# A change to a kernel

A Trainium2 kernel in raw Bass. Each change is traced through the code before it is run; then its result is given, and at the end why.

## The inputs

The reference program's inputs, by name, type and shape:

~~~text
x: float32 [2500, 512]
src: int32 [40000]
dst: int32 [40000]
edge_type_10: int32 [40000]
edge_weight: float32 [40000]
L0_gnn_Wq: float32 [2, 512, 512]
L0_gnn_bq: float32 [2, 512]
L0_gnn_Wk: float32 [2, 512, 512]
L0_gnn_bk: float32 [2, 512]
L0_gnn_Wv: float32 [2, 512, 512]
L0_gnn_bv: float32 [2, 512]
L0_gnn_Ws: float32 [2, 512, 512]
L0_gnn_bs: float32 [2, 512]
L0_gnn_W1: float32 [512, 1024]
L0_gnn_b1: float32 [1024]
L0_gnn_W2: float32 [1024, 512]
L0_gnn_b2: float32 [512]
L0_gnn_ln_g: float32 [512]
L0_gnn_ln_b: float32 [512]
~~~

## The kernel

This version passes the check below. Parts that the changes do not touch are left out, as marked.

~~~python
import concourse.bass as bass
from concourse import mybir
from contextlib import ExitStack
F32 = mybir.dt.float32
F32R = mybir.dt.float32r
U8 = mybir.dt.uint8
I32 = mybir.dt.int32
ALU = mybir.AluOpType
ACT = mybir.ActivationFunctionType
AX = mybir.AxisListType
P = 128
NODES, EDGES, C, HEADS, LAYERS = 2500, 40000, 512, 8, 2
HID = 2 * C
D = C // HEADS
KC = C // P
# ... lines 16 to 18 left out
TPS = 2
SE = TPS * P
EDGE_ROWS = -(-EDGES // SE)
STEPS = EDGE_ROWS + BLOCKS - 1
TILES = STEPS * TPS
STEP_GROUPS = 2
TABLE = STEP_GROUPS * P
CHUNKS = P // HEADS
CT = TILES // CHUNKS
SLOTS = CT * P
HALF = 8
BODY = 2 * HALF
# ... lines 31 to 36 stand in the diff
AGG = C + HEADS
DVE_HEADS2 = 5
XS = 4
LOCALS = 4
BIASES = 4
KEY_BIAS = slice(96, 98)
NONE = 255
OUTS = 3
SIDE = 3 * KC + 1
PER_STEP = -(-OUTS * SIDE // HALF)
# ... lines 47 to 49 left out
assert STEPS % BODY == 0 and TILES % CHUNKS == 0 and STEPS + HALF <= TABLE
# ... lines 51 to 54 left out
class Phase:
# ... lines 56 to 59 left out
    def ps(self, name, shape):
        return self.stack.enter_context(self.nc.psum_tensor(f"{self.tag}_{name}", shape, F32))
# ... lines 62 to 67 left out
def chain(eng, sem):
    count = [0]
    def link(ins):
        count[0] += 1
        ins.then_inc(sem, 1)
        eng.wait_ge(sem, count[0])
    return link
def eight_values(nc, engine, row, n, largest):
    return nc.values_load_multi_w_load_instructions(
        row[0:1, bass.ds(n, HALF)], engines=[engine], min_val=0, max_val=largest,
        skip_runtime_bounds_check_because="made on the chip as the number of a block, below BLOCKS for every step")[1]
def build_constants(nc, k):
    with ExitStack() as stack:
        ph = Phase(nc, stack, "const")
# ... lines 82 to 84 left out
        with nc.Block() as block:
# ... lines 86 to 90 left out
            def _(dve):
                link = chain(dve, steps)
                nc.vector.memset(k.ones[:], 1.0)
# ... lines 94 to 106 left out
def first_keys(nc, k):
    with ExitStack() as stack:
        ph = Phase(nc, stack, "keys0")
# ... lines 110 to 114 left out
        xt = ph.sb("xt", [P, XS, 2, KC, P], F32R)
        k_out = ph.sb("k_out", [P, KS, C])
        raw = ph.sb("raw", [P, 2, KC, C])
        flat_xt = lambda b, part: xt[:, b % XS, part].rearrange("p c n -> p (c n)")
        matrices = (k.Wk, k.Wq, k.Wv, k.Ws)
        split_at = (w_k, k.wq, k.w_v, k.w_skip)
        bias_rows = (k.bq, k.bv, k.bs)
        half = lambda i: slice(i * KC // 2, (i + 1) * KC // 2)
# ... lines 123 to 129 left out
        before, steps_before = ph.sb("before", [P, BLOCKS, BLOCKS]), ph.sb("steps_before", [P, BLOCKS, BLOCKS])
# ... lines 131 to 150 left out
        xt_ps = [ph.ps(f"xt_ps{i}", [P, C]) for i in range(2)]
        out_ps = [ph.ps(f"out_ps{i}", [P, C]) for i in range(2)]
        big = ph.ps("big", [P, 3 * STEP_GROUPS * TPS * P])
        small = ph.ps("small", [P, 512])
# ... lines 155 to 160 left out
        turned, hi_ready, lo_ready, product, out_done = (ph.sem(n) for n in ("turned", "hi_ready", "lo_ready", "product", "out_done"))
# ... lines 162 to 176 left out
        with nc.Block() as block:
            @block.sync
            def _(sp):
# ... lines 180 to 187 left out
                for b in range(BLOCKS):
# ... lines 189 to 191 left out
                    if b == 8:
                        sp.wait_ge(rows_split, 1)
                        for i in range(len(bias_rows)):
                            sp.dma_start(k.bias[32 * i + 1:32 * i + 2, :].bitcast(F32), rows_lo[32 * i:32 * i + 1, :].bitcast(F32)
# ... lines 196 to 200 left out
                    sp.dma_start(k.xt_d[b * P:(b + 1) * P, :], xt[:, b % XS].rearrange("p a c n -> p (a c n)").bitcast(F32)
# ... lines 202 to 220 left out
            def _(pool):
                pool.wait_ge(w_hi, 1)
                nc.gpsimd.tensor_tensor(k.wq[1][:], raw[:, 1], k.wq[0][:].bitcast(F32), ALU.subtract).then_inc(w_lo, 1)
# ... lines 224 to 234 left out
            def _(pe):
# ... lines 236 to 281 left out
                last.then_inc(product, 1)
                for b in range(1, BLOCKS):
# ... lines 284 to 288 left out
                    key_product(b, range(KC), True, True).then_inc(product, 1)
                    if b == 1:
                        pe.wait_ge(counted, 1)
                        nc.tensor.matmul(small[:, 0:BLOCKS + 1], k.ones[:], count[:], start=True, stop=True).then_inc(summed, 1)
# ... lines 293 to 299 left out
            def _(act):
                def load_x(b):
                    act.dma_start(x[:, b % XS, :], k.x[b * P:(b + 1) * P, :]).then_inc(x_in[b % XS], 16)
                def high_part(b):
                    act.wait_ge(turned, b + 1)
                    if b >= XS:
                        act.wait_ge(product, b - XS + 1)
                        act.wait_ge(xt_stored[b % XS], 16 * (b // XS))
                    nc.scalar.activation(flat_xt(b, 0), xt_ps[b % 2][:], ACT.Copy).then_inc(hi_ready, 1)
                def weight_high(i):
                    act.wait_ge(raw_in[i], 16)
                    nc.scalar.activation(split_at[i][0][:], raw[:, i % 2], ACT.Copy).then_inc(w_hi, 1)
# ... lines 312 to 325 left out
                for i in range(2):
                    act.wait_ge(k_raw_in[i], 16)
                    nc.scalar.activation(w_k[0][:, half(i)], raw[:, 0, half(i)], ACT.Copy).then_inc(k_hi, 1)
# ... lines 329 to 349 left out
            def _(dve):
# ... lines 351 to 353 left out
                def low_part(b):
                    dve.wait_ge(hi_ready, b + 1)
                    v.tensor_tensor(flat_xt(b, 1), xt_ps[b % 2][:], flat_xt(b, 0).bitcast(F32), ALU.subtract).then_inc(lo_ready, 1)
                def take_keys(b):
# ... lines 358 to 362 left out
                    dve.wait_ge(product, b + 1)
                    v.tensor_tensor(k_out[:, u, :], out_ps[b % 2][:], bias_k[:], ALU.add).then_inc(out_done, 1)
                def low_rows():
                    dve.wait_ge(rows_hi, 1)
                    for i in range(len(bias_rows)):
                        at = slice(32 * i, 32 * i + 1)
                        last = v.tensor_tensor(rows_lo[at, :], rows_raw[at, :], k.bias[at, :].bitcast(F32), ALU.subtract)
                    last.then_inc(rows_split, 1)
                def count_below(first, stop):
                    for b in range(first, stop):
                        last = v.tensor_scalar(below[:, b, :], dst_f[:], float(b * P), 0.0, ALU.is_lt, ALU.add,
                                               accum_out=count[:, b:b + 1])
                    return last
                def sizes():
# ... lines 377 to 381 left out
                    link(v.tensor_scalar(stop_row[:], start[:, 1:], float(SE - 1), None, ALU.add))
# ... lines 383 to 385 left out
                    link(v.tensor_tensor(n_steps[:], stop_row[:], first_row[:], ALU.subtract))
                    link(v.tensor_tensor(passed[:], start[:, 1:], start[:, 0:BLOCKS], ALU.is_gt))
                    link(v.tensor_tensor(n_steps[:], n_steps[:], passed[:], ALU.mult))
                def ranks():
                    link(v.scalar_tensor_tensor(rank[:], n_steps[:], float(P), numbers, ALU.mult, ALU.subtract))
                    link(v.tensor_tensor(before[:], rank[:].unsqueeze(1).to_broadcast([P, BLOCKS, BLOCKS]),
                                         rank[:].unsqueeze(2).to_broadcast([P, BLOCKS, BLOCKS]), ALU.is_gt))
                    link(v.tensor_tensor(steps_before[:], before[:], n_steps[:].unsqueeze(1).to_broadcast([P, BLOCKS, BLOCKS]),
                                         ALU.mult))
                    link(v.tensor_reduce(steps_start[:], steps_before[:], AX.X, ALU.add))
                    link(v.tensor_tensor(steps_end[:], steps_start[:], n_steps[:], ALU.add))
                def blocks_of_steps():
                    v.tensor_copy(of_block[:, 0, :], numbers)
                    v.tensor_reduce(of_block[:, 1, :], before[:], AX.X, ALU.add)
                    v.tensor_tensor(of_block[:, 2, :], first_row[:], steps_start[:], ALU.subtract)
                    link(v.tensor_scalar(of_block[:, 3, :], numbers, float(P), float(-BLOCKS * P), ALU.mult, ALU.add))
                    for g in range(STEP_GROUPS):
                        last = v.tensor_scalar(step_no[:, g:g + 1], k.iota_col[:], float(g * P), None, ALU.add)
# ... lines 404 to 408 left out
                    link(v.tensor_tensor(active[:], active[:], begun[:], ALU.mult))
                def rows_of_steps():
                    for g in range(STEP_GROUPS):
                        last = v.tensor_tensor(picked[:, g], active[:, g].unsqueeze(1).to_broadcast([P, 4, BLOCKS]), of_block[:],
                                               ALU.mult)
                    link(last)
                    link(v.tensor_reduce(of_step[:].rearrange("p g i -> p (g i)"),
                                         picked[:].rearrange("p g i b -> p (g i) b"), AX.X, ALU.add))
                    link(v.tensor_tensor(row_no[:], of_step[:, :, 2], step_no[:], ALU.add))
                    link(v.tensor_scalar(row_no[:], row_no[:], float(EDGE_ROWS - 1), 0.0, ALU.min, ALU.max))
                    v.tensor_copy(row_i[:], row_no[:]).then_inc(rows_known, 1)
                    v.tensor_scalar(block_lo[:], of_step[:, :, 3], float(BLOCKS * P), None, ALU.add).then_inc(lo_known, 1)
                def order_of_blocks():
                    places = of_block[:, 1, :].unsqueeze(1).to_broadcast([P, BLOCKS, BLOCKS])
                    link(v.tensor_tensor(before[:], places, numbers.unsqueeze(2).to_broadcast([P, BLOCKS, BLOCKS]), ALU.is_equal))
                    link(v.tensor_tensor(before[:], before[:], numbers.unsqueeze(1).to_broadcast([P, BLOCKS, BLOCKS]), ALU.mult))
                    link(v.tensor_reduce(order[:], before[:], AX.X, ALU.add))
                    v.tensor_copy(k.order_row[:], order[0:1, :])
                def own_edges():
                    dve.wait_ge(edges_cast, 1)
                    dve.wait_ge(lo_known, 1)
                    for g in range(STEP_GROUPS):
                        last = v.tensor_scalar(local[:, g, :], sdst_f[:, g, :], block_lo[:, g:g + 1], None, ALU.subtract)
                    link(last)
                    link(v.tensor_scalar(inside[:], local[:], 0.0, None, ALU.is_ge))
                    link(v.scalar_tensor_tensor(inside[:], local[:], float(P), inside[:], ALU.is_lt, ALU.mult))
                def only_own(out, of, none):
                    link(v.scalar_tensor_tensor(out[:], of[:], float(-none), inside[:], ALU.add, ALU.mult))
                    return v.tensor_scalar(out[:], out[:], float(none), None, ALU.add)
# ... lines 438 to 459 left out
                def scale_starts():
                    v.tensor_scalar(fresh[:, 1:SLOTS], fresh[:, 1:SLOTS], -BIG, None, ALU.mult).then_inc(fresh_known, 1)
                def link_chunks():
# ... lines 463 to 470 left out
                    v.tensor_tensor(k.link_f[:, :, a], goes_on[:, :, a], whole_chunk[:, :, b], ALU.mult)
                    v.tensor_tensor(k.link_b[:, :, b], goes_on[:, :, a], whole_chunk[:, :, a], ALU.mult)
                    v.tensor_copy(k.seed_b[:, :, b], goes_on[:, :, a])
                    link(v.tensor_copy(k.seed_f[:], goes_on[:]))
                    for t in (k.link_f, k.link_b, k.seed_f, k.seed_b):
                        v.tensor_scalar(t[:], t[:], -1.0, BIG, ALU.add, ALU.mult)
                def weight_low(i):
                    dve.wait_ge(w_hi, i)
                    v.tensor_tensor(split_at[i][1][:], raw[:, i % 2], split_at[i][0][:].bitcast(F32), ALU.subtract)
                def between(b):
# ... lines 481 to 483 left out
                    elif b == 3:
                        blocks_of_steps()
                        rows_of_steps()
                    elif b == 4:
                        order_of_blocks()
                    elif b == 5:
                        low_rows()
                    elif b in (7, 8):
                        weight_low(b - 5)
                    elif b == 9:
                        own_edges()
                    elif b == 10:
                        local_numbers()
                        edge_keys()
                    elif b == 12:
                        take_tables()
                        spread_keys()
                    elif b == 16:
                        mark_starts()
                    elif b == 17:
                        scale_starts()
                    elif b == BLOCKS - 1:
# ... lines 506 to 510 left out
                for i in range(2):
                    dve.wait_ge(k_hi, i + 1)
                    v.tensor_tensor(w_k[1][:, half(i)], raw[:, 0, half(i)], w_k[0][:, half(i)].bitcast(F32),
                                    ALU.subtract).then_inc(k_lo, 1)
# ... lines 515 to 522 left out
def side_product(nc, out, xt, w, bias, ones, c, n):
    if c == KC:
        return nc.tensor.matmul(out, ones, bias, start=False, stop=True)
    a, b = ((0, 0), (0, 1), (1, 0))[n]
    return nc.tensor.matmul(out, xt[:, a, c, :], w[b][:, c, :], start=c == 0 and n == 0, stop=False)
def gather_rows(nc, k, pool, table, rows, sources, index, held, first_index, wait_index, asked, arrived, rows_used):
# ... lines 529 to 534 left out
    def gather_half(half, turn, times):
        wait_index(half, turn, times)
        for s in range(HALF):
# ... lines 538 to 541 left out
            for t in range(TPS):
                at = bass.IndirectOffsetOnAxis(ap=index[:, turn, s * TPS + t:s * TPS + t + 1], axis=0)
                nc.gpsimd.indirect_dma_start(rows[:, slot, t, :], None, table, at).then_inc(arrived[slot], 16)
# ... lines 545 to 549 left out
def score(nc, k, layer):
    with ExitStack() as stack:
        ph = Phase(nc, stack, f"score{layer}")
# ... lines 553 to 556 left out
        rows = in_work(RING * TPS * C).rearrange("p (r t n) -> p r t n", t=TPS, n=C)
        prod = in_work(PRODS * TPS * C).rearrange("p (r t n) -> p r t n", t=TPS, n=C)
        index = in_work(2 * HALF * TPS).bitcast(I32).rearrange("p (q n) -> p q n", q=2)
        later = layer > 0
        if later:
            with ExitStack() as early:
                early.enter_context(nc.sbuf_tensor("score_pad", [P, BLOCKS * 2 * C - 2 * KC * C], F32))
                w_raw = early.enter_context(nc.sbuf_tensor("score_w_raw", [P, 2, KC, C], F32))
        q = ph.sb("q", [P, BLOCKS * 2 * C], F32R)
        hot = ph.sb("hot", [P, 2, PAIR], F32R)
# ... lines 567 to 574 stand in the diff
        asked = ph.sem("asked")
        local_in = [ph.sem(f"local_in{i}") for i in range(LOCALS)]
        squared, hot_ready, q_ready = ph.sem("squared"), ph.sem("hot_ready"), ph.sem("q_ready")
        multiplied, dve_summed = ph.sem("multiplied"), ph.sem("dve_summed")
        xt_in = [ph.sem("xt_in0"), ph.sem("xt_in1")]
        base_in = ph.sem("base_in")
        q_product, q_high, q_split = ph.sem("q_product"), ph.sem("q_high"), ph.sem("q_split")
        v_product, v_done, v_stored = ph.sem("v_product"), ph.sem("v_done"), ph.sem("v_stored")
        skip_product, skip_done, skip_stored = ph.sem("skip_product"), ph.sem("skip_done"), ph.sem("skip_stored")
        if later:
# ... lines 585 to 587 left out
        LOOPS = STEPS // BODY
        FULL = (BLOCKS - 1) // 2
        PAIRS = HALF // HOT_STEPS
        assert FULL * 2 + 1 == BLOCKS - 1 and LOOPS == FULL + 2
        with nc.Block() as block:
            @block.gpsimd
            def _(pool):
                gather_rows(nc, k, pool, k.k_d, rows, k.src_t[:].rearrange("p s t -> p (s t)"), index, 1, first_index,
                            lambda half, turn, times: pool.wait_ge(index_ready, half + 1), asked, k.k_in, [multiplied])
            @block.sync
            def _(sp):
# ... lines 599 to 601 left out
                def first_node(place):
                    return sp.snap(sp.value_load(k.order_row[0:1, bass.ds(place, 1)], min_val=0, max_val=BLOCKS - 1) * P)
                def load_xt(node, u):
                    sp.dma_start(xt[:, u].rearrange("p a c n -> p (a c n)").bitcast(F32), k.xt_d[bass.ds(node, P), :]
                                 ).then_inc(xt_in[u], 16)
                def load_base(node):
                    sp.dma_start(skip[:], k.x[bass.ds(node, P), :]).then_inc(base_in, 16)
                def store_skip(half, place):
                    node = first_node(place)
                    sp.wait_ge(skip_done, half + 1)
                    sp.dma_start(k.skip_d[layer][bass.ds(node, P), :], skip[:]).then_inc(skip_stored, 16)
# ... lines 613 to 616 left out
                def run_half(half, q, skip_before, place, next_place, now_base):
# ... lines 618 to 621 left out
                    if now_base:
                        node = first_node(place)
# ... lines 624 to 630 left out
                    if place is not None:
                        node = first_node(place)
                        sp.wait_ge(v_done, half + 2)
                        sp.dma_start(k.v_d[bass.ds(node, P), :], v_out[:]).then_inc(v_stored, 16)
# ... lines 635 to 653 left out
                sp.wait_ge(v_done, 2)
                sp.dma_start(k.v_d[bass.ds(node, P), :], v_out[:]).then_inc(v_stored, 16)
# ... lines 656 to 658 left out
                        half = 2 * it + q
                        run_half(half, q, half, half + 1, half + 2, True)
                h = 2 * FULL
                run_half(h, 0, h, h + 1, 0, True)
                run_half(h + 1, 1, h + 1, 0, None, True)
                locals_of(h + 2, (0,))
                store_skip(h + 2, 0)
                locals_of(h + 2, (1, 2, 3))
                sp.wait_ge(v_stored, 16 * (BLOCKS + 1))
                sp.wait_ge(skip_stored, 16 * BLOCKS)
# ... lines 669 to 689 stand in the diff
                    for h in range(2):
                        half = 2 * it + h
                        u = 1 - h
                        items = {"all": range(OUTS * SIDE), "rest": range(SIDE, OUTS * SIDE), None: ()}[sides[h]]
                        places = eight_values(nc, mybir.EngineType.PE, k.place_row, HALF * half, BLOCKS - 1)
                        for s in range(HALF):
                            n = BODY * it + HALF * h + s
                            place = places[s]
                            if s % HOT_STEPS == 0:
# ... lines 699 to 721 stand in the diff
                    body(it, ("all", "all"))
                body(FULL, ("all", "rest"))
# ... lines 724 to 734 stand in the diff
                    nc.vector.tensor_reduce(
# ... lines 736 to 749 stand in the diff
                dve.sem_inc(dve_summed, PRODS + RING)
                dve.sem_inc(v_stored, 16)
                dve.sem_inc(v_done, 1)
                dve.sem_inc(skip_done, 1)
                def weight_low(i):
                    dve.wait_ge(w_hi, i + 1)
                    nc.vector.tensor_tensor(split_at[i][1][:], w_raw[:, i], split_at[i][0][:].bitcast(F32), ALU.subtract
                                            ).then_inc(w_lo, 1)
                def body(it, sides, last, weights=False):
                    for h in range(2):
                        half = 2 * it + h
                        n = BODY * it + HALF * h
                        ends = last and h == 1
# ... lines 763 to 769 stand in the diff
                            if s > 0:
                                add_up(n + s - 1, before, s - 1)
# ... lines 772 to 782 stand in the diff
                with dve.Fori(1, FULL) as it:
                    body(it, ((True, True), (True, True)), False)
                body(FULL, ((True, True), (True, False)), False)
# ... lines 786 to 798 stand in the diff
                                         ).then_inc(squared, 1)
                    act.wait_ge(squared, pair + 1)
                    nc.scalar.activation(hot[:, slot, :], hot[:, slot, :].bitcast(F32), ACT.Relu, bias=k.ones[:, 0:1], scale=-1.0
                                         ).then_inc(hot_ready, 1)
                def weight_high(i):
# ... lines 804 to 810 stand in the diff
                def body(it, sides, weights=False, ends=False):
                    for s in range(BODY):
                        half = 2 * it + s // HALF
# ... lines 814 to 827 stand in the diff
                    body(it, ((True, True), (True, True)))
                body(FULL, ((True, True), (False, True)))
                body(FULL + 1, ((False, False), (False, False)), False, True)
        ph.give_back()
def soften_collect(nc, k, layer):
    more = layer + 1 < LAYERS
    with ExitStack() as stack:
        ph = Phase(nc, stack, f"coll{layer}")
        seeds = [ph.sb(f"seeds{i}", [1, HEADS, CHUNKS]) for i in range(2)]
        carry = [ph.sb(f"carry{i}", [1, HEADS, CHUNKS]) for i in range(2)]
        carry_ch = [ph.sb(f"carry_ch{i}", [1, CHUNKS, HEADS]) for i in range(2)]
        carry_col = ph.sb("carry_col", [P, 2])
        rows = ph.sb("rows", [P, V_RING, TPS, C])
        TURNS = 2 * V_RING // HALF
        index = ph.sb("index", [P, TURNS, HALF * TPS], I32)
        hot = ph.sb("hot", [P, HOTS, HOT_STEPS * TPS, P])
# ... lines 844 to 852 left out
        if more:
# ... lines 854 to 858 left out
            xt = ph.sb("xt", [P, 2, 2, KC, P], F32R)
            x, skip = ph.sb("x", [P, C]), ph.sb("skip", [P, C])
            k_out = ph.sb("k_out", [P, 2, C])
            flat_xt = lambda u, part: xt[:, u, part].rearrange("p c n -> p (c n)")
            half_rows = lambda i: slice(i * KC // 2, (i + 1) * KC // 2)
            matrices, split_at = (k.Wk, k.Wq), (w_k, k.wq)
            bias_rows = (k.bq, k.bv, k.bs, k.bk)
        banks = ph.ps("banks", [P, 8, 512])
# ... lines 867 to 886 left out
        if more:
# ... lines 888 to 891 left out
            hi_ready, lo_ready, product, k_taken = (ph.sem(n) for n in ("hi_ready", "lo_ready", "product", "k_taken"))
            xt_stored, k_stored = ([ph.sem(f"{n}{u}") for u in range(2)] for n in ("xt_stored", "k_stored"))
        LOOPS = STEPS // BODY
# ... lines 895 to 910 left out
        with nc.Block() as block:
            @block.gpsimd
            def _(pool):
                nc.gpsimd.tensor_copy(src_up[:], flip(k.src_t[:, 0:STEPS].rearrange("p s t -> p (s t)"))).then_inc(sources_turned, 1)
                pool.wait_ge(sources_turned, 1)
                gather_rows(nc, k, pool, k.v_d, rows, src_up[:], index, TURNS - 1, first_index,
                            lambda half, turn, times: pool.wait_ge(index_in[turn], 16 * (times + 1)), asked, k.v_in, [ev_dve, ev_act])
            @block.sync
            def _(sp):
# ... lines 920 to 931 left out
                def load_skip(j):
                    node = first_node(j)
                    wait_from(sp, x_ready, j)
                    sp.dma_start(skip[:], k.skip_d[layer][bass.ds(node, P), :]).then_inc(skip_in, 16)
                def store_xt(j, u):
                    node = first_node(j)
                    sp.wait_ge(lo_ready, j + 2)
                    sp.dma_start(k.xt_d[bass.ds(node, P), :], xt[:, u].rearrange("p a c n -> p (a c n)").bitcast(F32)
# ... lines 940 to 961 left out
                else:
# ... lines 963 to 971 left out
                    for i in range(BIASES):
                        for part, at in ((rows_hi, 32 * i), (rows_lo, 32 * i + 1)):
                            sp.dma_start(k.bias[at:at + 1, :].bitcast(F32), part[i:i + 1, :].bitcast(F32)).then_inc(rows_put, 16)
# ... lines 975 to 996 left out
            def _(pe):
# ... lines 998 to 1005 left out
                for i in range(2):
                    last = nc.tensor.matmul(cols[:, i:i + 1], carry_ch[i][:].rearrange("p c h -> p (c h)"),
                                            k.ones[0:1, 0:1], start=True, stop=True)
# ... lines 1009 to 1022 left out
                def key_product(j, u, items):
                    for i in items:
# ... lines 1025 to 1029 left out
                        if i == SIDE - 1:
                            last.then_inc(product, 1)
                def body(it, turns, products):
                    for s in range(BODY):
                        n = BODY * it + s
                        h = s // HALF
                        if s % HOT_STEPS == 0:
                            pe.wait_ge(hot_ready, BODY // HOT_STEPS * it + s // HOT_STEPS + 1)
                        step = pe.snap(n + (V_RING + 1))
                        pe.wait_ge(ev_dve, step)
                        pe.wait_ge(ev_act, step)
                        pe.wait_ge(added, step)
# ... lines 1042 to 1065 left out
            def _(dve):
# ... lines 1067 to 1098 left out
                for n in range(QUARTS + 1):
# ... lines 1100 to 1102 left out
                    if n > 0:
                        at = quarters[n - 1]
                        dve.wait_ge(max_known, n)
                        v.tensor_tensor(fwd[:, at], big[:, at], fwd[:, at], ALU.subtract).then_inc(less_max, 1)
# ... lines 1107 to 1114 left out
                def weigh(n, s, times, half):
                    if s % HALF == 0:
                        dve.wait_ge(e_placed, half + 1)
                    dve.wait_ge(k.v_in[s % V_RING], 16 * TPS * (gathered_before + times))
                    cut = DVE_HEADS2 * D
                    nc.vector.tensor_tensor(
# ... lines 1121 to 1123 left out
                        ALU.mult).then_inc(ev_dve, 1)
                def block_sums(node_block):
                    return k.work[:, bass.ds(node_block * AGG, AGG)]
                def add(n, s, own):
# ... lines 1128 to 1130 left out
                    nc.vector.tensor_tensor(at, at, sums[s % SUMS], ALU.add).then_inc(added, 1)
                def weight_low(m, i):
                    dve.wait_ge(w_hi, 2 * m + i + 1)
                    hi, lo = (part[:, half_rows(i)] for part in split_at[m])
                    v.tensor_tensor(lo, raw[:, i], hi.bitcast(F32), ALU.subtract).then_inc(w_lo, 1)
                def rows_low():
                    dve.wait_ge(rows_high, 1)
                    v.tensor_tensor(rows_lo[:], rows_raw[:], rows_hi[:].bitcast(F32), ALU.subtract).then_inc(rows_split, 1)
                def assemble(j, own, part):
                    sums_at, total = (block_sums(own)[:, at] for at in (slice(0, C), slice(C, AGG)))
                    if part == 0:
                        v.tensor_scalar(inv[:], total, 1e-16, None, ALU.add).then_inc(x_steps, 1)
                        dve.wait_ge(x_steps, 3 * j + 1)
                        v.reciprocal(inv[:], inv[:]).then_inc(x_steps, 1)
                    elif part == 1:
                        dve.wait_ge(x_steps, 3 * j + 2)
                        wait_from(dve, x_turned, j)
                        v.tensor_tensor(x[:].rearrange("p (h d) -> p h d", h=HEADS), sums_at.rearrange("p (h d) -> p h d", h=HEADS),
                                        inv[:].unsqueeze(2).to_broadcast([P, HEADS, D]), ALU.mult).then_inc(x_steps, 1)
                    else:
                        dve.wait_ge(x_steps, 3 * j + 3)
                        dve.wait_ge(skip_in, 16 * (j + 1))
                        v.tensor_tensor(x[:], x[:], skip[:], ALU.add).then_inc(x_ready, 1)
                def low_part(j, u):
                    dve.wait_ge(hi_ready, j + 1)
                    v.tensor_tensor(flat_xt(u, 1), xt_ps, flat_xt(u, 0).bitcast(F32), ALU.subtract).then_inc(lo_ready, 1)
# ... lines 1157 to 1218 left out
            def _(act):
# ... lines 1220 to 1222 left out
                for n in range(QUARTS + 1):
# ... lines 1224 to 1227 left out
                    if n > 0:
# ... lines 1229 to 1231 left out
                        nc.scalar.activation(e_up[:, g:g + m],
                                             back_bank(n - 1)[:, 0:m * P].rearrange("p (g c h) -> p g c h", g=m, h=HEADS),
                                             ACT.Copy).then_inc(e_known, 1)
# ... lines 1235 to 1237 left out
                def weight_high(m, i):
                    act.wait_ge(raw_in[i], 16 * (m + 1))
                    nc.scalar.activation(split_at[m][0][:, half_rows(i)], raw[:, i], ACT.Copy).then_inc(w_hi, 1)
                def rows_up():
                    act.wait_ge(rows_in, 16 * BIASES)
                    nc.scalar.activation(rows_hi[:], rows_raw[:], ACT.Copy).then_inc(rows_high, 1)
                def high_part(j, u, stored):
                    act.wait_ge(x_turned, j + 1)
                    wait_from(act, product, j - 1)
                    wait_from(act, xt_stored[u], stored)
                    nc.scalar.activation(flat_xt(u, 0), xt_ps, ACT.Copy).then_inc(hi_ready, 1)
                def take_k(j, u, stored):
                    act.wait_ge(product, j + 1)
                    wait_from(act, k_stored[u], stored)
                    nc.scalar.activation(k_out[:, u, :], out_ps[u], ACT.Copy).then_inc(k_taken, 1)
                def body(it, last, highs, takes, weights):
                    for s in range(BODY):
# ... lines 1255 to 1262 left out
                        for t in range(TPS):
                            for head in range(DVE_HEADS2, HEADS):
                                cut = slice(head * D, (head + 1) * D)
                                mult = nc.scalar.activation(ev[:, s % EVS, t, cut], rows[:, s % V_RING, t, cut], ACT.Copy,
                                                            scale=e_now[:, h, at * TPS + t, head:head + 1])
                        mult.then_inc(ev_act, 1)
# ... lines 1269 to 1302 left out
def finish(nc, k):
    GB = 4
    GROUPS = BLOCKS // GB
    GN = GB * P
    ZS = 4
    with ExitStack() as stack:
        ph = Phase(nc, stack, "mlp")
# ... lines 1310 to 1313 left out
        skip = ph.sb("skip", [P, GB, C])
# ... lines 1315 to 1348 left out
        with nc.Block() as block:
            @block.sync
            def _(sp):
                def load_skip(g):
                    if g > 0:
                        sp.wait_ge(skip_free, g)
                    rows = k.skip_d[LAYERS - 1][g * GN:(g + 1) * GN, :]
                    sp.dma_start(skip[:], rows.rearrange("(i p) c -> p i c", p=P)).then_inc(skip_in, 16)
                def load_enc(g):
                    if g > 0:
                        sp.wait_ge(enc_free, g)
                    rows = k.x[g * GN:(g + 1) * GN, :]
                    sp.dma_start(enc[:], rows.rearrange("(i p) c -> p i c", p=P)).then_inc(enc_in, 16)
                def store(b):
                    sp.wait_ge(out_ready, b + 1)
                    rows = min(P, NODES - b * P)
                    sp.dma_start(k.out[b * P:b * P + rows, :], z[0:rows, b % ZS, :]).then_inc(stored[b % ZS], 16)
# ... lines 1366 to 1390 left out
            def _(pool):
                def y_plus_b2(g):
                    for i in range(GB):
                        pool.wait_ge(turned, GB * g + i + 1)
                        nc.gpsimd.tensor_tensor(y[:, g % 2, i, :], y[:, g % 2, i, :], b2[:], ALU.add).then_inc(y_b2, 1)
                def h_low(g):
                    for f in range(FC):
                        pool.wait_ge(h_taken, 2 * (FC * g + f + 1))
                        nc.gpsimd.tensor_tensor(h_lo[:, f, :], h_all[:, f % 2, :], h_hi[:, f, :].bitcast(F32),
                                                ALU.subtract).then_inc(h_split, 1)
                def twice_enc(g):
                    pool.wait_ge(enc_in, 16 * (g + 1))
                    nc.gpsimd.tensor_tensor(enc[:], enc[:], enc[:], ALU.add).then_inc(enc_ready, 1)
                    pool.wait_ge(enc_ready, 2 * g + 1)
                    nc.gpsimd.tensor_tensor(enc[:], enc[:], shift[:].unsqueeze(1).to_broadcast([P, GB, C]),
                                            ALU.add).then_inc(enc_ready, 1)
                for i in (0, 1):
                    pool.wait_ge(w_hi, i + 1)
                    nc.gpsimd.tensor_tensor(split[i][1], raw[i], split[i][0].bitcast(F32), ALU.subtract).then_inc(w1_lo, 1)
# ... lines 1410 to 1420 left out
            def _(dve):
                v = nc.vector
                marks, roots = [0], [0]
                def mark(ins):
                    marks[0] += 1
                    ins.then_inc(steps, 1)
# ... lines 1427 to 1433 left out
                def first_norms(g):
# ... lines 1435 to 1459 left out
                    def shifts(i):
                        after(done[i])
                        v.scalar_tensor_tensor(y[:, par, i, :], y[:, par, i, :], y_scale[:, 1, i:i + 1], shift[:],
                                               ALU.mult, ALU.add).then_inc(y_ready, 1)
# ... lines 1464 to 1482 left out
                def y_low(g, i):
                    b = GB * g + i
                    dve.wait_ge(y_hi, b + 1)
                    v.tensor_tensor(yt_lo[:, :, i * P:(i + 1) * P], yt_ps[i % 2][:].rearrange("p (c n) -> p c n", c=KC),
                                    yt_hi[:, :, i * P:(i + 1) * P].bitcast(F32), ALU.subtract).then_inc(y_lo, 1)
# ... lines 1488 to 1493 left out
                def take(b):
# ... lines 1495 to 1498 left out
                    v.tensor_tensor(z[:, b % ZS, :], z_ps[b % 2][:], y[:, b // GB % 2, b % GB, :], ALU.add).then_inc(z_taken, 1)
# ... lines 1500 to 1503 left out
                def last_norms(pair):
# ... lines 1505 to 1521 left out
                    for n, b in enumerate(pair):
                        at = z[:, b % ZS, :]
                        v.tensor_scalar(at, at, z_mean_var[:, b % 2, 0:1], z_scale[:, 1, b % 2:b % 2 + 1],
                                        ALU.subtract, ALU.mult).then_inc(out_ready, 1)
                first_norms(0)
                for i in (2, 3):
                    dve.wait_ge(w_hi, i + 1)
                    v.tensor_tensor(split[i][1], raw[i], split[i][0].bitcast(F32), ALU.subtract).then_inc(w2_lo, 1)
# ... lines 1530 to 1552 left out
            def _(act):
                roots = [0]
                def root(scale, mean_var):
                    roots[0] += 1
                    act.wait_ge(var_known, roots[0])
                    nc.scalar.activation(scale[:, 0], mean_var[:, :, 1], ACT.Sqrt, bias=k.eps[:, 0:1]).then_inc(std_known, 1)
                def y_high(g, blocks):
                    for i in blocks:
                        act.wait_ge(turned, GB * g + i + 1)
                        nc.scalar.activation(yt_hi[:, :, i * P:(i + 1) * P], yt_ps[i % 2][:].rearrange("p (c n) -> p c n", c=KC),
                                             ACT.Copy).then_inc(y_hi, 1)
                def h_high(g, f):
# ... lines 1565 to 1568 left out
                    nc.scalar.activation(h_all[:, f % 2, :], h_ps[f % 2][:], ACT.Relu, bias=b1[:, f:f + 1]).then_inc(h_taken, 1)
                    nc.scalar.activation(h_hi[:, f, :], h_ps[f % 2][:], ACT.Relu, bias=b1[:, f:f + 1]).then_inc(h_taken, 1)
                def weight_high(i):
                    act.wait_ge(raw_in[i], 16)
                    nc.scalar.activation(split[i][0], raw[i], ACT.Copy).then_inc(w_hi, 1)
# ... lines 1574 to 1655 left out
def graph_attention(nc, x, src, dst, Wq, bq, Wk, bk, Wv, bv, Ws, bs, W1, b1, W2, b2, ln_g, ln_b, out):
# ... lines 1657 to 1661 left out
    k.skip_d = [nc.dram_tensor(f"skip_rows{layer}", [ROWS, C], F32).ap() for layer in range(LAYERS)]
# ... lines 1663 to 1665 left out
    with ExitStack() as stack:
        ph = Phase(nc, stack, "all")
        k.ident, k.iota_row, k.ones = (ph.sb(n, [P, P]) for n in ("ident", "iota_row", "ones"))
# ... lines 1669 to 1671 left out
        with ExitStack() as graph:
# ... lines 1673 to 1680 left out
            k.bias = gr.sb("bias", [P, C], F32R)
            k.k_in = [gr.sem(f"k_in{i}") for i in range(RING)]
# ... lines 1683 to 1715 left out
~~~

## The check

Each version is built for the chip and then run in the instruction-level simulator with its race detector on. The run must end, and the outputs must be finite and agree with the reference within bounds. A version can fail by a data race, a semaphore race, a deadlock, NaN or inf, wrong values, a read of memory that it has not written, or a refusal by the build. The simulator fills memory that was never written with NaN and refuses most reads of bytes that still belong to an earlier tile.

## Change 1, to the kernel above

~~~diff
--- before.py
+++ after.py
@@ -31,6 +31,7 @@
 LISTED = STEPS + HALF
 RING, V_RING = HALF, BODY
 PRODS = 2
+Q_SLOTS = 3
 EVS, SUMS = 4, 2
 HOT_STEPS, HOTS = 2, 4
 PAIR = HOT_STEPS * SE
@@ -567,8 +568,12 @@
         local = ph.sb("local", [P, LOCALS, PAIR], U8)
         v_out, skip = ph.sb("v_out", [P, C]), ph.sb("skip", [P, C])
         xt = ph.sb("xt", [P, 2, 2, KC, P], F32R)
-        q_ps = [ph.ps(f"q_ps{i}", [P, TPS, C]) for i in range(2)]
-        new_q, new_v, new_skip = (ph.ps(n, [P, C]) for n in ("new_q", "new_v", "new_skip"))
+        q_ps = [ph.ps(f"q_ps{i}", [P, TPS, C]) for i in range(Q_SLOTS)]
+        q_slots = [s % Q_SLOTS for s in range(BODY - 1)] + [1]
+        new = [ph.ps(f"new{i}", [P, C]) for i in range(2)]
+        new_q, new_v, new_skip = (lambda half, i=i: new[(half + i) % 2][:] for i in range(OUTS))
+        def steps_since(s):
+            return next(d for d in range(1, BODY + 1) if q_slots[(s - d) % BODY] == q_slots[s])
         q_at = lambda b, part: q[:, bass.ds(b * (2 * C) + part * C, C)]
         gathered_before = layer * STEPS // RING
         first_index, index_ready = ph.sem("first_index"), ph.sem("index_ready")
@@ -669,21 +674,23 @@
             @block.tensor
             def _(pe):
                 pe.sem_inc(q_ready, RING)
-                def product(item, u, half):
+                def product(item, u, half, h, rest):
                     which, i = item // SIDE, item % SIDE
                     c, n = (KC, 0) if i == SIDE - 1 else (i // 3, i % 3)
                     out, w, done = ((new_q, k.wq, q_product), (new_v, k.w_v, v_product), (new_skip, k.w_skip, skip_product))[which]
                     if i == 0:
                         if which == 0:
-                            pe.wait_ge(q_split, half + 1)
+                            pe.wait_ge(v_done, half + 1)
                         elif which == 1:
+                            pe.wait_ge(skip_done, half + 1)
+                        elif rest:
                             pe.wait_ge(v_done, half + 1)
                         else:
-                            pe.wait_ge(skip_done, half + 1)
+                            pe.wait_ge(q_split, half + 2)
                         if later and which > 0:
                             pe.wait_ge(w_lo, which)
                     at = slice(32 * which, 32 * which + 2)
-                    ins = side_product(nc, out[:], xt[:, u], w, k.bias[at, :], k.ones[at, :].bitcast(F32R), c, n)
+                    ins = side_product(nc, out(h), xt[:, u], w, k.bias[at, :], k.ones[at, :].bitcast(F32R), c, n)
                     if i == SIDE - 1:
                         ins.then_inc(done, 1)
                 def body(it, sides):
@@ -699,23 +706,23 @@
                                 pe.wait_ge(hot_ready, PAIRS * half + s // HOT_STEPS + 1)
                             if s == Q_BY and sides[h] == "all":
                                 pe.wait_ge(q_split, half + 2)
-                            pe.wait_ge(multiplied, n + RING - 1)
+                            pe.wait_ge(multiplied, n + (RING + 1 - min(steps_since(HALF * h + s), Q_SLOTS)))
                             parts = q[:, bass.ds(place * (2 * C), 2 * C)]
                             for t in range(TPS):
                                 e = (s % HOT_STEPS * TPS + t) * P
                                 for part in range(2):
-                                    last = nc.tensor.matmul(q_ps[s % 2][:, t, :], hot[:, s // HOT_STEPS % 2, e:e + P],
+                                    last = nc.tensor.matmul(q_ps[q_slots[HALF * h + s]][:, t, :], hot[:, s // HOT_STEPS % 2, e:e + P],
                                                             parts[:, part * C:(part + 1) * C], start=part == 0, stop=part == 1)
                             last.then_inc(q_ready, 1)
                             for i in range(s * PER_STEP, (s + 1) * PER_STEP):
                                 if i < len(items):
                                     if i == 0:
                                         pe.wait_ge(xt_in[u], 16 * (it + h + 1))
-                                    product(items[i], u, half)
+                                    product(items[i], u, half, h, sides[h] == "rest")
                 pe.wait_ge(xt_in[0], 16)
                 for i in range(SIDE):
                     c, n = (KC, 0) if i == SIDE - 1 else (i // 3, i % 3)
-                    last = side_product(nc, new_q[:], xt[:, 0], k.wq, k.bias[0:2, :], k.ones[0:2, :].bitcast(F32R), c, n)
+                    last = side_product(nc, new_q(1), xt[:, 0], k.wq, k.bias[0:2, :], k.ones[0:2, :].bitcast(F32R), c, n)
                 last.then_inc(q_product, 1)
                 pe.wait_ge(q_split, 1)
                 with pe.Fori(0, FULL) as it:
@@ -724,11 +731,11 @@
                 body(FULL + 1, (None, None))
             @block.vector
             def _(dve):
-                def multiply(step, s, times):
+                def multiply(step, h, s, times):
                     dve.wait_ge(k.k_in[s % RING], 16 * TPS * (gathered_before + times))
                     dve.wait_ge(q_ready, step)
                     dve.wait_ge(dve_summed, step)
-                    nc.vector.tensor_tensor(prod[:, s % PRODS], q_ps[s % 2][:], rows[:, s % RING], ALU.mult
+                    nc.vector.tensor_tensor(prod[:, s % PRODS], q_ps[q_slots[HALF * h + s]][:], rows[:, s % RING], ALU.mult
                                             ).then_inc(multiplied, 1)
                 def add_up(n, step, s):
                     dve.wait_ge(multiplied, step)
@@ -736,14 +743,14 @@
                         k.edge[:, bass.ds(n * TPS, TPS), :],
                         prod[:, s % PRODS].rearrange("p t (h d) -> p t h d", d=D), AX.X, ALU.add
                     ).then_inc(dve_summed, 1)
-                def q_low(place):
+                def q_low(place, h):
                     dve.wait_ge(q_high, place + 1)
-                    nc.vector.tensor_tensor(q_at(place, 1), new_q[:], q_at(place, 0).bitcast(F32), ALU.subtract
+                    nc.vector.tensor_tensor(q_at(place, 1), new_q(h), q_at(place, 0).bitcast(F32), ALU.subtract
                                             ).then_inc(q_split, 1)
-                def take_skip(half):
+                def take_skip(half, h):
                     dve.wait_ge(skip_product, half)
                     dve.wait_ge(base_in, 16 * half)
-                    nc.vector.tensor_tensor(skip[:], new_skip[:], skip[:], ALU.add).then_inc(skip_done, 1)
+                    nc.vector.tensor_tensor(skip[:], new_skip(h), skip[:], ALU.add).then_inc(skip_done, 1)
                 sources = k.src_t[:].rearrange("p s t -> p (s t)")
                 dve.sem_inc(index_ready, 1)
                 dve.sem_inc(multiplied, RING)
@@ -763,7 +770,7 @@
                         step = None
                         for s in range(HALF):
                             before, step = step, dve.snap(n + (s + RING + 1))
-                            multiply(step, s, half + 1)
+                            multiply(step, h, s, half + 1)
                             if s == 0 and not ends:
                                 nc.vector.tensor_copy(index[:, 1 - h, :], sources[:, bass.ds((half + 1) * HALF * TPS, HALF * TPS)]
                                                       ).then_inc(index_ready, 1)
@@ -772,11 +779,11 @@
                             if weights and h == 0 and s == 1:
                                 weight_low(1)
                             if s == 1 and sides[h][0]:
-                                take_skip(half)
-                            if s == 4 and sides[h][1]:
-                                q_low(half + 1)
+                                take_skip(half, 1 - h)
+                            if s == 3 and sides[h][1]:
+                                q_low(half + 1, h)
                         add_up(n + HALF - 1, step, HALF - 1)
-                q_low(0)
+                q_low(0, 1)
                 if later:
                     weight_low(0)
                 body(0, ((False, True), (True, True)), False, later)
@@ -786,13 +793,13 @@
                 body(FULL + 1, ((True, False), (False, False)), True)
             @block.scalar
             def _(act):
-                def q_hi(place):
+                def q_hi(place, h):
                     act.wait_ge(q_product, place + 1)
-                    nc.scalar.activation(q_at(place, 0), new_q[:], ACT.Copy).then_inc(q_high, 1)
-                def take_v(half):
+                    nc.scalar.activation(q_at(place, 0), new_q(h), ACT.Copy).then_inc(q_high, 1)
+                def take_v(half, h):
                     act.wait_ge(v_product, half + 1)
                     act.wait_ge(v_stored, 16 * (half + 1))
-                    nc.scalar.activation(v_out[:], new_v[:], ACT.Copy).then_inc(v_done, 1)
+                    nc.scalar.activation(v_out[:], new_v(h), ACT.Copy).then_inc(v_done, 1)
                 def one_hot(pair, part, slot, times):
                     act.wait_ge(local_in[part], 16 * times)
                     nc.scalar.activation(hot[:, slot, :], local[:, part, :], ACT.Square, bias=k.iota_col[:, 0:1], scale=-1.0
@@ -804,7 +811,7 @@
                     act.wait_ge(w_raw_in[i], 16)
                     nc.scalar.activation(split_at[i][0][:], w_raw[:, i], ACT.Copy).then_inc(w_hi, 1)
                 one_hot(0, 0, 0, 1)
-                q_hi(0)
+                q_hi(0, 1)
                 one_hot(1, 1, 1, 1)
                 if later:
                     weight_high(0)
@@ -814,14 +821,14 @@
                         n = BODY * it + s
                         if s % HOT_STEPS == HOT_STEPS - 1 and not (ends and s >= BODY - 2 * HOT_STEPS + 1):
                             ahead = s % HALF // HOT_STEPS + 2
-                            act.wait_ge(multiplied, n + RING + 1)
+                            act.wait_ge(q_ready, n + RING + 1)
                             one_hot(PAIRS * half + ahead, ahead % LOCALS, ahead % 2, half + ahead // LOCALS + 1)
                         if weights and s == 0:
                             weight_high(1)
-                        if s % HALF == 3 and sides[s // HALF][0]:
-                            q_hi(half + 1)
-                        if s % HALF == 6 and sides[s // HALF][1]:
-                            take_v(half)
+                        if s % HALF == 2 and sides[s // HALF][0]:
+                            q_hi(half + 1, s // HALF)
+                        if s % HALF == 5 and sides[s // HALF][1]:
+                            take_v(half, s // HALF)
                 if later:
                     body(0, ((True, True), (True, True)), True)
                 with act.Fori(1 if later else 0, FULL) as it:
~~~

### Trace

1. The diff, hunk by hunk.
 - A constant `Q_SLOTS = 3`.
 - PSUM in `score`: `q_ps` grows from 2 to 3 tensors. `new_q`, `new_v`, `new_skip` become functions over two banks `new[0]`, `new[1]`. A table `q_slots` and `steps_since` are added.
 - PE `product`: the waits on `v_done`, `skip_done`, `q_split` are reassigned and there is a `rest` flag.
 - PE body: the `multiplied` threshold, the slot of `q_ps`, and the first product's bank change.
 - DVE: slot and bank arguments are added, and `q_low` moves from s=4 to s=3.
 - ACT: bank arguments are added, `one_hot` waits on `q_ready` instead of `multiplied`, `q_hi` moves from s=3 to s=2, and `take_v` from s=6 to s=5.

2. PSUM space. Each `q_ps` is 2*512*4 = 4096 bytes, two banks. Three take 12288 bytes and two `new` take 4096, so 16384 bytes, all 8 banks. The Trainium skill's PSUM page gives 8 banks of 2 KiB per partition, so the printed tensors fit exactly.

3. Slots of `q_ps`. `q_slots` is 0,1,2 repeated for s=0..14, then 1 for s=15. Distances: s=0 is 4 (from 12), s=1 is 2 (from 15), s=2 is 4 (from 14), s=3..14 are 3, s=15 is 2 (from 13). Could PE overwrite a slot still being read? `multiplied` starts at RING=8 and is 8+m+1 after the multiply of step m. The threshold `n + (RING + 1 - min(...))` is n+7 at distance 2, meaning step n-2 is done, and n+6 otherwise, meaning step n-3 is done. At s=0 that is stronger than the needed n-4. `multiply` reads `q_slots[HALF * h + s]`, the same index. This closes.

4. `one_hot` on ACT. At s=1 it fills hot slot 0 with pair 2. It waits for `q_ready` at n+RING+1, and PE posts RING+n+1 with the last matmul of step n. PE alone reads `hot`, and its matmuls complete in program order (tensor engine page of the Trainium skill). The dropped `multiplied` wait guarded nothing else printed here.

5. Banks of the side products. At h=0: q in 0, v in 1, skip in 0. At h=1: q in 1, v in 0, skip in 1. In "all" halves the banks alternate, so each product must wait for the reader of the product two earlier.
 - q(half) follows v(half-1). `v_done` starts at 1, and `take_v(half-1)` brings it to half+1, which is the value awaited.
 - v(half) follows skip(half-1). `skip_done` starts at 1, and `take_skip(half)` brings it to half+1, the value awaited.
 - skip(half) follows q(half). `q_low(half+1)` brings `q_split` to half+2, and it follows `q_high`, so both reads are covered.
 - In the "rest" half, skip follows v(half-1), and `v_done` at half+1 covers that.

 The readers use matching banks: `take_skip(half, 1 - h)` reads the bank of the previous half, while `q_low`, `q_hi` and `take_v` use their own h. No two engines share a bank unordered.

6. Do the new waits block in an "all" half? SIDE = 13 and PER_STEP = ceil(39/8) = 5. Items 0..12 (q) fall in steps 0..2, v starts at item 13 in step 2, and skip at item 26 in step 5.
 - Item 13 waits for `skip_done` half+1. DVE posts it at s=1, after `multiply` of step 1, and PE has issued step 1 already. `skip_product` at half came at step 7 of the previous half. It proceeds.
 - Item 26 waits for `q_split` half+2 from DVE s=3. That needs PE step 3 and `q_hi` at ACT s=2, which needs item 12 in step 2. It proceeds.
 - Item 0 waits for `take_v(half-1)` at ACT s=5 of the previous half. That needs item 25, issued ahead of item 26 in step 5, and `v_stored` 16*half, fed by an earlier half's store. No later PE work is needed there.

7. First trip, half 0. The first q product uses `new_q(1)` = bank 1, and `pe.wait_ge(q_split, 1)` precedes the loop. q(0) needs `v_done` 1 and v(0) needs `skip_done` 1, both posted by `dve.sem_inc`. These are met.

8. The last side trip is `body(FULL, ("all", "rest"))` at h=1, with half = 2*FULL+1. Its items are `range(SIDE, OUTS * SIDE)`, starting at 13. Does the spacing of step 6 hold when v is no longer preceded by the q items? In step s=0, PE issues its main matmuls, posting `q_ready` = RING+n+1 for this half's first n. Then i runs 0..4, and `items[0]` = 13 gives which=1, i=0. The changed line is `elif which == 1: pe.wait_ge(skip_done, half + 1)`, so PE needs 2*FULL+2 in `skip_done` while still inside step 0.

9. Who posts that value? The initial 1 plus `take_skip` in halves 1..2*FULL gives 2*FULL+1. The missing increment is `take_skip(half, 1 - h)` of this very half. On DVE it stands under `if s == 1 and sides[h][0]`, after `multiply(step, h, s, half + 1)` of s=1. There `step` = n+1+RING+1 = RING+n+2, and `dve.wait_ge(q_ready, step)` needs PE's step 1. PE posts that only after the five items of step 0, the first of which is blocked. DVE holds at `q_ready` = RING+n+1, and PE holds at `skip_done` = 2*FULL+1.

10. Could another increment break the circle? `skip_done` is otherwise incremented only by `dve.sem_inc(skip_done, 1)` before the loops. `q_ready` comes only from PE's initial increment and the step matmuls. `xt_in` is waited for before item 0 and cannot help. In the earlier code v at this place waited for `v_done` half+1, posted by ACT in the previous half. `skip_done` was needed only at list index 13, in step 2, after step 1 had been issued. The circle is therefore new and does not depend on timing.

11. Weighing: slots, banks and values agree in step 3 and step 5, and nothing printed suggests a race or a space failure. The cycle PE -> `skip_done` -> DVE s=1 -> `q_ready` -> PE arises in the "rest" half of the first layer on every schedule. The forecast is a deadlock there, before any output is produced.

Verdict before the run: it deadlocks (chance of passing: 3 in 100).

### Result

The version deadlocked.

~~~text
DeadlockException: Deadlock detected!
simulate(): machine quiescent with 15 timeline(s) still parked — deadlock:
  Core 0: DVE waits for PE, PE waits for DVE.
  The program has branches, so an instruction said to be still to come may never run.
  Core 0: DVE is stuck at I-3556 (EventSemaphore, just before kernel.py:738): score0_q_ready (Sem135) is 161 and must be >= 162. PE I-2589 (Matmult, kernel.py:714) would add 1, but comes 10 instructions after I-2568, where PE is stuck; 22 more instructions would add to it.
  Core 0: PE is stuck at I-2568 (Matmult, kernel.py:528): score0_skip_done (Sem148) is 19 and must be >= 20. DVE I-3562 (TensorTensor, kernel.py:753) would add 1, but comes 4 instructions after I-3556, where DVE is stuck; 1 more instruction would add to it.
  Core 0: SP is stuck at I-15953 (FusedRegOps, just before kernel.py:617): score0_skip_done (Sem148) is 19 and must be >= 20. DVE I-3562 (TensorTensor, kernel.py:753) would add 1, but comes 4 instructions after I-3556, where D
~~~

## Trying a fix

Steps 8 to 10 found it: PE at `score0_skip_done` 19 needs 20, and DVE at `score0_q_ready` 161 needs 162. Bank 0 legitimately needs that wait; skip needs only `v_done`. A repair can put v after step 1, and issuing skip first suffices. The SP line is cut.

~~~diff
--- before.py
+++ after.py
@@ -698,5 +698,6 @@
                         half = 2 * it + h
                         u = 1 - h
-                        items = {"all": range(OUTS * SIDE), "rest": range(SIDE, OUTS * SIDE), None: ()}[sides[h]]
+                        items = {"all": range(OUTS * SIDE), "rest": [*range(2 * SIDE, OUTS * SIDE), *range(SIDE, 2 * SIDE)],
+                                 None: ()}[sides[h]]
                         places = eight_values(nc, mybir.EngineType.PE, k.place_row, HALF * half, BLOCKS - 1)
                         for s in range(HALF):
~~~

Skip starts in step 0 in bank 1, whose last reader `take_v(half - 1)` belongs to the previous half. V starts at index 13 in step 2, when DVE can finish `take_skip` at s=1. V ends at index 25, in step 5, and `take_v` waits for it. All 26 items and both bank waits stay. The risk is a left-out SP line that takes `skip_product` as the last use of `xt`, though the last `run_half` passes None as `next_place`. Chance of passing: 87 in 100.

The patched version passed the check.

The run confirms that skip before v ends the deadlock in the simulator; the patched version was not run on a chip. The patch cures the fault: each product keeps its bank and its wait. It gives up the early end of v in the "rest" half, which moves from step 2 to step 5, as in an "all" half. The pass shows no harm from the `xt` risk that the forecast raised.

## Why change 1 failed

The deciding rule comes from the code: a wait must not need an increment that depends on later work of the same queue. Before the change, v at this place waited for `v_done`, posted in the previous half, and skip asked for `skip_done` only in step 2. A chip would hang too (not run). The Trainium skill's page on debugging hangs lists unsatisfiable semaphore waits as a cause.

The trace in hindsight. The cause was reached as it occurred. Steps 8 and 9 decided it, and step 10 rightly adds that v formerly waited for a value that the previous half posts.

One remark in step 4 is too broad: "PE alone reads `hot`" leaves out ACT, whose Relu reads `hot` in place. That Relu posts `hot_ready`, which PE awaits before the matmuls that post `q_ready`, and ACT waits for `q_ready` before it refills `hot`, so the step's conclusion stands.

The pass of the patched version supports steps 2 to 6 in the simulator, since the patch leaves the slots, the banks, the waits and the items of an "all" half as they were. It does not settle them for a chip.

To carry over. When a change gives interleaved work a wait on another engine's same-iteration result, recompute where that work falls in every shortened or offset variant of the item list. Check that the waiting engine has by then issued what the other engine needs.
